# A change to a kernel

A Trainium2 kernel in raw Bass. Each change is traced through the code before it is run; then its result is given, and at the end why.

## The inputs

From the reference program:

~~~python
kernel_name = 'mk_dlrm_tower_d1_rec_r8_b0b5d6'
~~~

The reference program's inputs, by name, type and shape:

~~~text
dense_ctx: float32 [2048, 16]
ids: int32 [2048, 27]
tbl_0: float32 [1250, 128]
tbl_1: float32 [125000, 128]
tbl_2: float32 [12500, 128]
tbl_3: float32 [1000, 128]
tbl_4: float32 [1250, 128]
tbl_5: float32 [1000, 128]
tbl_6: float32 [1250, 128]
tbl_7: float32 [1250, 128]
tbl_8: float32 [1250, 128]
tbl_9: float32 [1250, 128]
tbl_10: float32 [12500, 128]
tbl_11: float32 [1250, 128]
tbl_12: float32 [1250, 128]
tbl_13: float32 [1250, 128]
tbl_14: float32 [12500, 128]
tbl_15: float32 [12500, 128]
tbl_16: float32 [12500, 128]
tbl_17: float32 [1000, 128]
tbl_18: float32 [12500, 128]
tbl_19: float32 [12500, 128]
tbl_20: float32 [1250, 128]
tbl_21: float32 [1000, 128]
tbl_22: float32 [12500, 128]
tbl_23: float32 [1250, 128]
tbl_24: float32 [1000, 128]
tbl_25: float32 [1250, 128]
tbl_26: float32 [1250, 128]
W_top1: float32 [367, 512]
b_top1: float32 [512]
W_top2: float32 [512, 256]
b_top2: float32 [256]
W_top3: float32 [256, 1]
~~~

## The kernel

This version passes the check below.

~~~python
from contextlib import ExitStack
import numpy as np
import concourse.bass as bass
from concourse import mybir
F32 = mybir.dt.float32
F32R = mybir.dt.float32r
I32 = mybir.dt.int32
U32 = mybir.dt.uint32
ALU = mybir.AluOpType
ACT = mybir.ActivationFunctionType
P = 128
BATCH = 2048
FEATURES = 27
DIM = 128
DENSE = 16
VOCAB = [1250, 125000, 12500, 1000, 1250, 1000, 1250, 1250, 1250, 1250, 12500, 1250, 1250, 1250,
         12500, 12500, 12500, 1000, 12500, 12500, 1250, 1000, 12500, 1250, 1000, 1250, 1250]
HIDDEN1, HIDDEN2 = 512, 256
N_HOT = [10] * 8
MOST_HOT, LEAST_HOT = max(N_HOT), min(N_HOT)
HOT = sorted(range(FEATURES), key=lambda f: (VOCAB[f], f))[:MOST_HOT]
COLD = [f for f in range(FEATURES) if f not in HOT] + HOT[LEAST_HOT:]
ORDER = COLD + HOT[:LEAST_HOT]
MOST_COLD = FEATURES - LEAST_HOT
CHUNKS_OF = [-(-VOCAB[f] // P) for f in HOT]
CHUNK_AT = [sum(CHUNKS_OF[:k]) for k in range(MOST_HOT)]
ALL_CHUNKS = sum(CHUNKS_OF)
MAX_CHUNKS = max(CHUNKS_OF)
WIDTHS = sorted(set(CHUNKS_OF))
TILES = BATCH // P
GROUP_TILES = 2
COLS = GROUP_TILES * P
GROUPS = TILES // GROUP_TILES
STRIPS = 4
STRIP = P // STRIPS
PAIR_COLS = FEATURES - 1
BANK_ROWS = 16
PAIR_BANKS = COLS // (STRIPS * BANK_ROWS)
TILE_BANKS = PAIR_BANKS // GROUP_TILES
FILL_RING = 4
IDS_RING = 6
ONE_HOT_RING = 20
RAW_SLOTS = 4
WARM = 10
def hot_fills(g):
    return [(k, min(2, N_HOT[g] - k)) for k in range(0, N_HOT[g], 2)]
def cold_fills(g):
    n = FEATURES - N_HOT[g]
    return [(c, min(4, n - c)) for c in range(0, n, 4)]
def order():
    steps = []
    for g in range(GROUPS):
        hot = [("hot", g, j) for j in range(len(hot_fills(g)))]
        cold = [[("cold", g, t, j) for j in range(len(cold_fills(g)))] for t in range(GROUP_TILES)]
        if g == 0:
            steps += hot[:3] + cold[0] + hot[3:] + [("pairs", g, 0)] + cold[1][:2] + [("pairs", g, 1)] + cold[1][2:]
        else:
            b = g - 1
            steps += [hot[0]] + ([("layer3", b - 1)] if b > 0 else [])
            steps += [("pairs", b, 2), hot[1], ("pairs", b, 3), hot[2]] + cold[0][:2] + [hot[3]] + cold[0][2:4]
            steps += hot[4:] + cold[0][4:] + [("layer1", b), ("pairs", g, 0)] + cold[1][:2]
            steps += [("layer2", b, 0), ("pairs", g, 1)] + cold[1][2:] + [("layer2", b, 1)]
    return steps + [("pairs", GROUPS - 1, 2), ("layer3", GROUPS - 2), ("pairs", GROUPS - 1, 3)]
STEPS = order()
def numbered(*kinds):
    return {step: n for n, step in enumerate(s for s in STEPS if s[0] in kinds)}
FILL = numbered("hot", "cold")
HOT_FILL = numbered("hot")
COLD_FILL = numbered("cold")
BANK = numbered("pairs")
NEXT_HOT = {a: b for a, b in zip(list(HOT_FILL), list(HOT_FILL)[1:])}
def halves(k):
    n = CHUNKS_OF[k]
    return (0, n // 2), (n // 2, n)
def one_hot_parts():
    found, chunk = {}, 0
    for step in HOT_FILL:
        k0, n = hot_fills(step[1])[step[2]]
        for k in range(k0, k0 + n):
            for half, (c0, c1) in enumerate(halves(k)):
                found[step, k, half] = len(found), chunk
                chunk += c1 - c0
    return found
PARTS = one_hot_parts()
PART_ENDS = [first + halves(k)[half][1] - halves(k)[half][0] for (_, k, half), (_, first) in PARTS.items()]
def runs_of(step):
    k0, n = hot_fills(step[1])[step[2]]
    widths = CHUNKS_OF[k0:k0 + n]
    return [(w, widths.index(w), widths.index(w) + widths.count(w)) for w in sorted(set(widths))]
def localised_through(n):
    return sum(len(runs_of(step)) for step in list(HOT_FILL)[:n + 1])
def parts_through(step):
    return max(number for (s, _, _), (number, _) in PARTS.items() if s == step) + 1
def parts_in_the_way(end):
    return sum(1 for last in ([0] + PART_ENDS)[:-1] if last < end - ONE_HOT_RING)
PAIRS = FEATURES * (FEATURES - 1) // 2
CHUNKS = -(-(PAIRS + DENSE) // P)
HIGH = FEATURES - STRIPS * CHUNKS
LOW_SLOTS = -(-(HIGH - 1) // STRIPS)
SLOTS = LOW_SLOTS + CHUNKS
K2 = HIDDEN1 // P
M2 = HIDDEN2 // P
MOVES = HIGH - 1
def place(i):
    strip = (i - 1) % STRIPS
    return strip, SLOTS - len(range(strip, PAIR_COLS, STRIPS)) + (i - 1) // STRIPS
def homes():
    filled = {i: i for i in range(HIGH, FEATURES)}
    found = {}
    def put(name, n, high):
        strip, slot = place(high)
        found[name] = strip, slot - LOW_SLOTS, filled[high]
        filled[high] += n
    put(0, DENSE, STRIP - DENSE)
    for low in reversed(range(1, HIGH)):
        put(low, low, min(filled, key=lambda i: (filled[i], i)))
    assert all(PAIR_COLS <= n <= STRIP for n in filled.values())
    return found
HOMES = homes()
ALL_LOWS = list(range(1, HIGH)) + [0]
def lows_of(chunk):
    return [low for low in ALL_LOWS if HOMES[low][1] == chunk]
LAST_ORDER = [2, 1, 0]
POOL_LAST_0, SP_LAST_0 = lows_of(0)[:2], lows_of(0)[2:]
def contraction_rows():
    def pair(i, j):
        hi, lo = max(ORDER[i], ORDER[j]), min(ORDER[i], ORDER[j])
        return hi * (hi - 1) // 2 + lo
    rows = [None] * (CHUNKS * P)
    for i in range(1, FEATURES):
        if i < HIGH:
            strip, chunk, first = HOMES[i]
        else:
            strip, chunk, first = place(i)[0], place(i)[1] - LOW_SLOTS, 0
        at = chunk * P + STRIP * strip + first
        rows[at:at + i] = [pair(i, j) for j in range(i)]
    strip, chunk, first = HOMES[0]
    at = chunk * P + STRIP * strip + first
    rows[at:at + DENSE] = range(PAIRS, PAIRS + DENSE)
    return rows
def wait_count(engine, semaphore, count):
    if count > 0:
        engine.wait_ge(semaphore, count)
def build(nc, ids, ids_hot, tables, dense, w1, w2, vectors_dram, out):
    with ExitStack() as ctx:
        def sb(name, shape, dtype=F32):
            return ctx.enter_context(nc.sbuf_tensor(name, shape, dtype))
        def sem(name):
            return ctx.enter_context(nc.semaphore(name))
        ids_sb = sb("ids_sb", [P, TILES * FEATURES], I32)
        rows = sb("rows", [P, GROUP_TILES, MOST_COLD, DIM])
        hot_ids = sb("hot_ids", [P, IDS_RING, 2 * COLS], I32)
        table_hi = sb("table_hi", [P, ALL_CHUNKS, DIM], F32R)
        table_lo = sb("table_lo", [P, ALL_CHUNKS, DIM], F32R)
        one_hot = sb("one_hot", [P, ONE_HOT_RING, COLS], F32R)
        first_row_int = sb("first_row_int", [P, len(WIDTHS)], I32)
        first_row = sb("first_row", [P, len(WIDTHS)])
        ident = sb("ident", [P, P])
        et = sb("et", [P, COLS, FEATURES])
        w1_sb = sb("w1_sb", [P, CHUNKS, HIDDEN1])
        w2_sb = sb("w2_sb", [P, K2, HIDDEN2])
        vectors = sb("vectors", [P, K2 + 2 * M2])
        b1_sb, b2_sb, w3_sb = vectors[:, 0:K2], vectors[:, K2:K2 + M2], vectors[:, K2 + M2:K2 + 2 * M2]
        y_row = sb("y_row", [1, COLS])
        work = sb("work", [P, max(SLOTS + K2 + M2, (RAW_SLOTS - 1) * MAX_CHUNKS * DIM // COLS), COLS])
        pair_cols = work[:, 0:SLOTS, :]
        low_cols, zt = work[:, 0:LOW_SLOTS, :], work[:, LOW_SLOTS:SLOTS, :]
        h1, h2 = work[:, SLOTS:SLOTS + K2, :], work[:, SLOTS + K2:SLOTS + K2 + M2, :]
        work_flat = work[:, :, :].rearrange("p a b -> p (a b)")
        raw = [work_flat[:, s * MAX_CHUNKS * DIM:(s + 1) * MAX_CHUNKS * DIM] for s in range(RAW_SLOTS - 1)]
        raw.append(w1_sb[:, :, :].rearrange("p a b -> p (a b)"))
        fill_ps = [ctx.enter_context(nc.psum_tensor(f"fill_ps{i}", [P, 512], F32)) for i in range(FILL_RING)]
        pair_ps = [ctx.enter_context(nc.psum_tensor(f"pair_ps{i}", [P, 512], F32)) for i in range(2)]
        mlp_ps = [ctx.enter_context(nc.psum_tensor(f"mlp_ps{i}", [P, 512], F32)) for i in range(2)]
        y_ps = mlp_ps[0][0:1, COLS:2 * COLS]
        first_ids_in = sem("first_ids_in")
        ids_in = sem("ids_in")
        rows_in = [[sem(f"rows_in{t}_{j}") for j in range(-(-MOST_COLD // 4))] for t in range(GROUP_TILES)]
        hot_ids_in = [sem(f"hot_ids_in{s}") for s in range(IDS_RING)]
        raw_in = [sem(f"raw_in{s}") for s in range(RAW_SLOTS)]
        hi_made = sem("hi_made")
        lo_made = sem("lo_made")
        hot_made = sem("hot_made")
        hot_used = sem("hot_used")
        consts = sem("consts")
        ident_ok = sem("ident_ok")
        first_row_ok = sem("first_row_ok")
        hot_ids_local = sem("hot_ids_local")
        cold_full = sem("cold_full")
        fill_moved = sem("fill_moved")
        pair_full = sem("pair_full")
        pair_moved_v = sem("pair_moved_v")
        pair_moved_a = sem("pair_moved_a")
        zt_clear = sem("zt_clear")
        z_in = sem("z_in")
        z_last_in = [sem(f"z_last_in{c}") for c in range(CHUNKS)]
        dense_in = sem("dense_in")
        w_in = sem("w_in")
        h1_full = sem("h1_full")
        h1_done = sem("h1_done")
        h2_full = sem("h2_full")
        h2_done = sem("h2_done")
        y_full = sem("y_full")
        y_done = sem("y_done")
        stored = sem("stored")
        N_W = 3
        LAST = GROUPS - 1
        block = ctx.enter_context(nc.Block())
        def complete_zt(engine, g, lows, landed):
            engine.wait_ge(pair_moved_v, (g + 1) * PAIR_BANKS)
            engine.wait_ge(pair_moved_a, (g + 1) * PAIR_BANKS)
            for low in lows:
                strip, chunk, first = HOMES[low]
                row = STRIP * strip + first
                if low == 0:
                    engine.dma_start(zt[row:row + DENSE, chunk, :],
                                     dense[:, g * COLS:(g + 1) * COLS]).then_inc(dense_in, 16)
                else:
                    from_row, slot = STRIP * place(low)[0], place(low)[1]
                    engine.dma_start(zt[row:row + low, chunk, :],
                                     low_cols[from_row:from_row + low, slot, :]).then_inc(landed, 16)
        def gathered(g, t, j):
            return 16 * sum(cold_fills(i)[j][1] for i in range(g + 1) if j < len(cold_fills(i)))
        def mlp_psum(m):
            return mlp_ps[m // 2][:, (m % 2) * COLS:(m % 2 + 1) * COLS]
        def raw_table(k):
            return raw[k % RAW_SLOTS][:, 0:CHUNKS_OF[k] * DIM].rearrange("p (c d) -> p c d", d=DIM)
        def load_hot_ids(engine, step):
            _, g, j = step
            k0, n = hot_fills(g)[j]
            slot = HOT_FILL[step] % IDS_RING
            engine.dma_start(hot_ids[:, slot, 0:n * COLS],
                             ids_hot[g, k0 * COLS:(k0 + n) * COLS].partition_broadcast(P)
                             ).then_inc(hot_ids_in[slot], 16)
        def move_pairs(engine, g, bank, strips, moved, copy):
            engine.wait_ge(pair_full, BANK["pairs", g, bank] + 1)
            for s in strips:
                frm = pair_ps[bank % 2][STRIP * s:STRIP * s + PAIR_COLS, 0:BANK_ROWS * PAIR_COLS].rearrange(
                    "p (r g) -> p g r", r=BANK_ROWS)
                at = bank // TILE_BANKS * P + s * STRIP + bank % TILE_BANKS * BANK_ROWS
                for q in range(STRIPS):
                    last = copy(pair_cols[STRIP * q:STRIP * q + PAIR_COLS, place(q + 1)[1]:, at:at + BANK_ROWS],
                                frm[:, q::STRIPS, :])
            last.then_inc(moved, 1)
        @block.sync
        def _(sp):
            def load_table(k):
                wait_count(sp, lo_made, k - RAW_SLOTS + 1)
                sp.dma_start(raw[k % RAW_SLOTS][:, 0:CHUNKS_OF[k] * DIM],
                             tables[HOT[k]].rearrange("(p c) d -> p (c d)", p=P)).then_inc(raw_in[k % RAW_SLOTS], 16)
            sp.dma_start(ids_sb[:, 0:FEATURES], ids[:, 0:FEATURES]).then_inc(first_ids_in, 16)
            for k in range(3):
                load_table(k)
            sp.dma_start(ids_sb[:, FEATURES:], ids[:, FEATURES:]).then_inc(ids_in, 16)
            for k in range(3, MOST_HOT):
                load_table(k)
            def store(g):
                sp.wait_ge(y_done, g + 1)
                sp.dma_start(out[0:1, g * COLS:(g + 1) * COLS], y_row[0:1, :]).then_inc(stored, 16)
            fills = list(HOT_FILL)
            for step in STEPS:
                if step[0] == "hot" and HOT_FILL[step] + IDS_RING < len(fills):
                    sp.wait_ge(hot_made, parts_through(step))
                    load_hot_ids(sp, fills[HOT_FILL[step] + IDS_RING])
                elif step[0] == "pairs" and step[2] == PAIR_BANKS - 1 and step[1] < LAST:
                    complete_zt(sp, step[1], ALL_LOWS, z_in)
                elif step[0] == "layer3":
                    store(step[1])
            complete_zt(sp, LAST, lows_of(2), z_last_in[2])
            complete_zt(sp, LAST, SP_LAST_0, z_in)
            store(LAST)
            sp.wait_ge(stored, 16 * GROUPS)
        @block.gpsimd
        def _(pool):
            for n, width in enumerate(WIDTHS):
                nc.gpsimd.iota(first_row_int[:, n:n + 1], pattern=[[0, 1]], base=0,
                               channel_multiplier=width).then_inc(consts, 1)
            nc.gpsimd.memset(ident[:, :], 0.0).then_inc(ident_ok, 1)
            pool.wait_ge(ident_ok, 1)
            nc.gpsimd.affine_select(out=ident[:, :], in_=ident[:, :], compare_op=ALU.not_equal, fill=1.0, base=0,
                                    pattern=[[-1, P]], channel_multiplier=1).then_inc(ident_ok, 1)
            pool.wait_ge(first_ids_in, 16)
            for g in range(GROUPS):
                for t in range(GROUP_TILES):
                    tile = g * GROUP_TILES + t
                    if tile == 1:
                        pool.wait_ge(ids_in, 16)
                    for j, (c0, n) in enumerate(cold_fills(g)):
                        if g > 0:
                            freed = ("cold", g - 1, t, min(j, len(cold_fills(g - 1)) - 1))
                            pool.wait_ge(cold_full, COLD_FILL[freed] + 1)
                        for c in range(c0, c0 + n):
                            f = COLD[c]
                            nc.gpsimd.indirect_dma_start(
                                out=rows[:, t, c, :], out_offset=None, in_=tables[f],
                                in_offset=bass.IndirectOffsetOnAxis(
                                    ap=ids_sb[:, tile * FEATURES + f:tile * FEATURES + f + 1].bitcast(U32), axis=0),
                            ).then_inc(rows_in[t][j], 16)
            complete_zt(pool, LAST, lows_of(1), z_last_in[1])
            complete_zt(pool, LAST, POOL_LAST_0, z_last_in[0])
        @block.tensor
        def _(pe):
            def fill_bank(step):
                n = FILL[step]
                wait_count(pe, fill_moved, n + 1 - FILL_RING)
                return fill_ps[n % FILL_RING]
            def transposes(step):
                _, g, t, j = step
                c0, n = cold_fills(g)[j]
                pe.wait_ge(rows_in[t][j], gathered(g, t, j))
                bank = fill_bank(step)
                for c in range(n):
                    last = nc.tensor.transpose(bank[:, c * P:(c + 1) * P], rows[:, t, c0 + c, :], ident[:, :])
                last.then_inc(cold_full, 1)
            def look_up(step):
                _, g, j = step
                k0, n = hot_fills(g)[j]
                bank = fill_bank(step)
                for k in range(k0, k0 + n):
                    if all(N_HOT[i] <= k for i in range(g)):
                        pe.wait_ge(hi_made, k + 1)
                        pe.wait_ge(lo_made, k + 1)
                    to = bank[:, (k - k0) * COLS:(k - k0 + 1) * COLS]
                    for half, (c0, c1) in enumerate(halves(k)):
                        part, first = PARTS[step, k, half]
                        pe.wait_ge(hot_made, part + 1)
                        for c in range(c0, c1):
                            hot = one_hot[:, (first + c - c0) % ONE_HOT_RING, :]
                            nc.tensor.matmul(to, table_hi[:, CHUNK_AT[k] + c, :], hot, start=(c == 0), stop=False)
                            last = nc.tensor.matmul(to, table_lo[:, CHUNK_AT[k] + c, :], hot,
                                                    start=False, stop=(c == CHUNKS_OF[k] - 1))
                        last.then_inc(hot_used, 1)
            def row_pairs(step):
                _, g, bank = step
                t = bank // TILE_BANKS
                if bank % TILE_BANKS == 0:
                    pe.wait_ge(fill_moved, 1 + max(FILL["cold", g, t, len(cold_fills(g)) - 1],
                                                   FILL["hot", g, len(hot_fills(g)) - 1]))
                wait_count(pe, pair_moved_v, BANK[step] - 1)
                wait_count(pe, pair_moved_a, BANK[step] - 1)
                for r in range(BANK_ROWS):
                    for s in range(STRIPS):
                        row = t * P + s * STRIP + bank % TILE_BANKS * BANK_ROWS + r
                        last = nc.tensor.matmul(
                            pair_ps[bank % 2][32 * s:32 * s + PAIR_COLS, r * PAIR_COLS:(r + 1) * PAIR_COLS],
                            et[:, row, 0:FEATURES - 1], et[:, row, 1:FEATURES], start=True, stop=True)
                last.then_inc(pair_full, 1)
            def layer1(g):
                if g == 0:
                    pe.wait_ge(w_in, 16 * N_W)
                pe.wait_ge(z_in, (g + 1) * (16 * MOVES))
                pe.wait_ge(dense_in, (g + 1) * 16)
                wait_count(pe, y_done, g)
                for m in range(K2):
                    for c in range(CHUNKS):
                        last = nc.tensor.matmul(mlp_psum(m), w1_sb[:, c, m * P:(m + 1) * P], zt[:, c, :],
                                                start=(c == 0), stop=(c == CHUNKS - 1))
                    if m % 2 == 1:
                        last.then_inc(h1_full, 1)
            def layer1_last():
                pe.wait_ge(fill_moved, len(FILL))
                for c in LAST_ORDER:
                    pe.wait_ge(z_last_in[c], 16 * len(lows_of(c) if c else POOL_LAST_0))
                    if c == 0:
                        pe.wait_ge(z_in, LAST * (16 * MOVES) + 16 * (len(SP_LAST_0) - 1))
                        pe.wait_ge(dense_in, 16 * GROUPS)
                    for m in range(K2):
                        last = nc.tensor.matmul(fill_ps[m][:, 0:COLS], w1_sb[:, c, m * P:(m + 1) * P], zt[:, c, :],
                                                start=(c == LAST_ORDER[0]), stop=(c == LAST_ORDER[-1]))
                        if c == LAST_ORDER[-1]:
                            last.then_inc(h1_full, 1)
            def layer2(g, m):
                for c in range(K2):
                    if m == 0:
                        done = c if g == LAST else max(c, 1)
                        pe.wait_ge(h1_done, g * K2 + done + 1)
                    last = nc.tensor.matmul(mlp_ps[m][:, 0:COLS], w2_sb[:, c, m * P:(m + 1) * P], h1[:, c, :],
                                            start=(c == 0), stop=(c == K2 - 1))
                last.then_inc(h2_full, 1)
            def layer3(g):
                for c in range(M2):
                    pe.wait_ge(h2_done, g * M2 + c + 1)
                    last = nc.tensor.matmul(y_ps, w3_sb[:, c:c + 1], h2[:, c, :],
                                            start=(c == 0), stop=(c == M2 - 1))
                last.then_inc(y_full, 1)
            pe.wait_ge(ident_ok, 2)
            for step in STEPS:
                if step[0] == "hot":
                    look_up(step)
                elif step[0] == "cold":
                    transposes(step)
                elif step[0] == "pairs":
                    row_pairs(step)
                elif step[0] == "layer1":
                    layer1(step[1])
                elif step[0] == "layer2":
                    layer2(step[1], step[2])
                else:
                    layer3(step[1])
            for _ in range(WARM):
                nc.tensor.matmul(mlp_ps[1][:, 0:COLS], w2_sb[:, 0, 0:P], h1[:, 0, :], start=True, stop=True)
            layer1_last()
            pe.wait_ge(y_done, LAST)
            for m in range(M2):
                layer2(LAST, m)
            layer3(LAST)
        @block.scalar
        def _(act):
            for step in list(HOT_FILL)[:IDS_RING]:
                load_hot_ids(act, step)
            def load_weights():
                act.wait_ge(lo_made, MOST_HOT)
                act.dma_start(w1_sb[:, :, :], w1.rearrange("(c p) n -> p c n", p=P)).then_inc(w_in, 16)
                act.dma_start(w2_sb[:, :, :], w2.rearrange("(c p) n -> p c n", p=P)).then_inc(w_in, 16)
                act.dma_start(vectors[:, :], vectors_dram).then_inc(w_in, 16)
            def make_high(k):
                act.wait_ge(raw_in[k % RAW_SLOTS], 16 * (k // RAW_SLOTS + 1))
                nc.scalar.copy(table_hi[:, CHUNK_AT[k]:CHUNK_AT[k] + CHUNKS_OF[k], :],
                               raw_table(k)).then_inc(hi_made, 1)
            def move_cold(step):
                _, g, t, j = step
                c0, n = cold_fills(g)[j]
                act.wait_ge(cold_full, COLD_FILL[step] + 1)
                nc.scalar.copy(et[:, t * P:(t + 1) * P, c0:c0 + n].rearrange("p r f -> p f r"),
                               fill_ps[FILL[step] % FILL_RING][:, 0:n * P].rearrange("p (f r) -> p f r", f=n)
                               ).then_inc(fill_moved, 1)
            def move_hot(step):
                _, g, j = step
                k0, n = hot_fills(g)[j]
                slot = ORDER.index(HOT[k0])
                if j == 0:
                    wait_count(act, pair_full, g * PAIR_BANKS)
                act.wait_ge(hot_used, parts_through(step))
                nc.scalar.copy(et[:, :, slot:slot + n].rearrange("p r f -> p f r"),
                               fill_ps[FILL[step] % FILL_RING][:, 0:n * COLS].rearrange("p (f r) -> p f r", f=n)
                               ).then_inc(fill_moved, 1)
            def relu1(g, m):
                last = g == LAST
                act.wait_ge(h1_full, g * (K2 // 2) + (m if last else m // 2) + 1)
                nc.scalar.activation(h1[:, m, :], fill_ps[m][:, 0:COLS] if last else mlp_psum(m), ACT.Relu,
                                     bias=b1_sb[:, m:m + 1]).then_inc(h1_done, 1)
            def relu2(g, m):
                act.wait_ge(h2_full, g * M2 + m + 1)
                nc.scalar.activation(h2[:, m, :], mlp_ps[m][:, 0:COLS], ACT.Relu,
                                     bias=b2_sb[:, m:m + 1]).then_inc(h2_done, 1)
            def pairs(step):
                _, g, bank = step
                if bank == 0:
                    if g == 0:
                        act.wait_ge(zt_clear, 1)
                    wait_count(act, z_in, g * (16 * MOVES))
                move_pairs(act, g, bank, (2, 3), pair_moved_a, nc.scalar.copy)
            early = []
            for k in range(4):
                make_high(k)
            for step in STEPS:
                if step[0] == "hot":
                    if step[1] == 0:
                        for k in range(2 * step[2] + 4, min(2 * step[2] + 6, MOST_HOT)):
                            make_high(k)
                    if step[1] > 0 and step[2] < 2:
                        early.append(step)
                        continue
                    move_hot(step)
                    if step == ("hot", 0, len(hot_fills(0)) - 1):
                        load_weights()
                elif step[0] == "cold":
                    move_cold(step)
                elif step[0] == "pairs":
                    pairs(step)
                    if step[2] == PAIR_BANKS - 1:
                        for filled in early:
                            move_hot(filled)
                        early = []
                elif step[0] == "layer1":
                    if step[1] == 0:
                        act.wait_ge(w_in, 16 * N_W)
                    for m in range(K2):
                        relu1(step[1], m)
                elif step[0] == "layer2":
                    relu2(step[1], step[2])
            for m in range(K2):
                relu1(LAST, m)
            for m in range(M2):
                relu2(LAST, m)
        @block.vector
        def _(dve):
            dve.wait_ge(consts, len(WIDTHS))
            nc.vector.tensor_copy(first_row[:, :], first_row_int[:, :]).then_inc(first_row_ok, 1)
            dve.wait_ge(first_row_ok, 1)
            def make_low(k):
                c0, c1 = CHUNK_AT[k], CHUNK_AT[k] + CHUNKS_OF[k]
                dve.wait_ge(raw_in[k % RAW_SLOTS], 16 * (k // RAW_SLOTS + 1))
                dve.wait_ge(hi_made, k + 1)
                nc.vector.tensor_tensor(table_lo[:, c0:c1, :], raw_table(k), table_hi[:, c0:c1, :].bitcast(F32),
                                        ALU.subtract).then_inc(lo_made, 1)
            def localise_ids(step):
                slot = HOT_FILL[step] % IDS_RING
                dve.wait_ge(hot_ids_in[slot], 16 * (HOT_FILL[step] // IDS_RING + 1))
                for width, k0, k1 in runs_of(step):
                    ids = hot_ids[:, slot, k0 * COLS:k1 * COLS]
                    n = WIDTHS.index(width)
                    nc.vector.tensor_scalar(ids.bitcast(F32), ids, first_row[:, n:n + 1], None, ALU.subtract
                                            ).then_inc(hot_ids_local, 1)
            def make_one_hots(step, k):
                slot = HOT_FILL[step] % IDS_RING
                k0 = hot_fills(step[1])[step[2]][0]
                ids = hot_ids[:, slot, (k - k0) * COLS:(k - k0 + 1) * COLS].bitcast(F32)
                dve.wait_ge(hot_ids_local, localised_through(HOT_FILL[step]))
                for half, (c0, c1) in enumerate(halves(k)):
                    part, first = PARTS[step, k, half]
                    wait_count(dve, hot_used, parts_in_the_way(first + c1 - c0))
                    for c in range(c0, c1):
                        last = nc.vector.tensor_scalar(one_hot[:, (first + c - c0) % ONE_HOT_RING, :], ids,
                                                       float(c), None, ALU.is_equal)
                    last.then_inc(hot_made, 1)
            def output(g):
                dve.wait_ge(y_full, g + 1)
                wait_count(dve, stored, 16 * g)
                nc.vector.tensor_copy(y_row[0:1, :], y_ps).then_inc(y_done, 1)
            def tables_of(step):
                k0, n = hot_fills(step[1])[step[2]]
                return range(k0, k0 + n)
            localise_ids(("hot", 0, 0))
            for step in HOT_FILL:
                if step[1] == 0:
                    for k in tables_of(step):
                        make_low(k)
                        make_one_hots(step, k)
                        if k == tables_of(step)[0]:
                            localise_ids(NEXT_HOT[step])
            dve.wait_ge(lo_made, MOST_HOT)
            nc.vector.memset(zt, 0.0).then_inc(zt_clear, 1)
            dve.wait_ge(zt_clear, 1)
            for step in STEPS:
                if step[0] == "hot" and NEXT_HOT.get(step, ("hot", 0, 0))[1] > 0:
                    following = NEXT_HOT[step]
                    for k in tables_of(following):
                        make_one_hots(following, k)
                        if k == tables_of(following)[0] and following in NEXT_HOT:
                            localise_ids(NEXT_HOT[following])
                elif step[0] == "pairs":
                    _, g, bank = step
                    if bank == 0:
                        wait_count(dve, z_in, g * (16 * MOVES))
                    move_pairs(dve, g, bank, (0, 1), pair_moved_v, nc.vector.tensor_copy)
                elif step[0] == "layer3":
                    output(step[1])
            output(LAST)
def kernel(**inputs):
    import concourse.bacc as bacc
    from concourse.bass_utils import run_bass_kernel_spmd
    nc = bacc.Bacc("TRN2", target_bir_lowering=False, num_devices=1)
    arrays = {}
    def dram(name, array):
        array = np.ascontiguousarray(array)
        arrays[name] = array
        return nc.dram_tensor(name, array.shape, mybir.dt.from_np(array.dtype), kind="ExternalInput").ap()
    def by_tile(columns):
        n = columns.shape[1]
        return columns.reshape(P, TILES, n).transpose(2, 1, 0).reshape(n, BATCH)
    ids_np = np.asarray(inputs["ids"])
    hot_np = by_tile(ids_np[:, HOT]).reshape(MOST_HOT, GROUPS, COLS).transpose(1, 0, 2).reshape(GROUPS, MOST_HOT * COLS)
    ids = dram("ids_d", ids_np.reshape(P, TILES * FEATURES))
    ids_hot = dram("ids_hot_d", hot_np)
    tables = []
    for f in range(FEATURES):
        rows = np.asarray(inputs[f"tbl_{f}"])
        if f in HOT:
            rows = np.concatenate([rows, np.zeros((-len(rows) % P, DIM), rows.dtype)])
        tables.append(dram(f"tbl_{f}_d", rows))
    dense = dram("dense_d", by_tile(np.asarray(inputs["dense_ctx"])))
    w1_np = np.zeros((CHUNKS * P, HIDDEN1), np.float32)
    for row, source in enumerate(contraction_rows()):
        if source is not None:
            w1_np[row] = inputs["W_top1"][source]
    w1 = dram("w1_d", w1_np)
    w2 = dram("w2_d", inputs["W_top2"])
    vectors = dram("vectors_d", np.concatenate(
        [np.asarray(inputs[name]).reshape(-1, P).T for name in ("b_top1", "b_top2", "W_top3")], axis=1))
    out = nc.dram_tensor("out_d", (1, BATCH), F32, kind="ExternalOutput").ap()
    build(nc, ids, ids_hot, tables, dense, w1, w2, vectors, out)
    result = run_bass_kernel_spmd(nc, [arrays], core_ids=[0])
    return np.ascontiguousarray(result.results[0]["out_d"].reshape(TILES, P).T).reshape(BATCH, 1)
~~~

## The check

Each version is built for the chip and then run in the instruction-level simulator with its race detector on. The run must end, and the outputs must be finite and agree with the reference within bounds. A version can fail by a data race, a semaphore race, a deadlock, NaN or inf, wrong values, a read of memory that it has not written, or a refusal by the build. The simulator fills memory that was never written with NaN and refuses most reads of bytes that still belong to an earlier tile.

## Change 1, to the kernel above

~~~diff
--- before.py
+++ after.py
@@ -31,6 +31,7 @@
 GROUP_TILES = 2
 COLS = GROUP_TILES * P
 GROUPS = TILES // GROUP_TILES
+LAST = GROUPS - 1
 STRIPS = 4
 STRIP = P // STRIPS
 PAIR_COLS = FEATURES - 1
@@ -41,7 +42,6 @@
 IDS_RING = 6
 ONE_HOT_RING = 20
 RAW_SLOTS = 4
-WARM = 10
 def hot_fills(g):
     return [(k, min(2, N_HOT[g] - k)) for k in range(0, N_HOT[g], 2)]
 def cold_fills(g):
@@ -59,8 +59,10 @@
             steps += [hot[0]] + ([("layer3", b - 1)] if b > 0 else [])
             steps += [("pairs", b, 2), hot[1], ("pairs", b, 3), hot[2]] + cold[0][:2] + [hot[3]] + cold[0][2:4]
             steps += hot[4:] + cold[0][4:] + [("layer1", b), ("pairs", g, 0)] + cold[1][:2]
-            steps += [("layer2", b, 0), ("pairs", g, 1)] + cold[1][2:] + [("layer2", b, 1)]
-    return steps + [("pairs", GROUPS - 1, 2), ("layer3", GROUPS - 2), ("pairs", GROUPS - 1, 3)]
+            steps += [("layer2", b, 0), ("pairs", g, 1)] + cold[1][2:]
+            if g < LAST:
+                steps.append(("layer2", b, 1))
+    return steps + [("pairs", LAST, 2), ("layer2", LAST - 1, 1), ("pairs", LAST, 3), ("layer3", LAST - 1)]
 STEPS = order()
 def numbered(*kinds):
     return {step: n for n, step in enumerate(s for s in STEPS if s[0] in kinds)}
@@ -69,6 +71,13 @@
 COLD_FILL = numbered("cold")
 BANK = numbered("pairs")
 NEXT_HOT = {a: b for a, b in zip(list(HOT_FILL), list(HOT_FILL)[1:])}
+def strips_of(engine, g, bank):
+    alone = {("dve", 1): range(STRIPS), ("act", 1): range(0)} if g == LAST else {
+        ("act", 2): range(STRIPS), ("dve", 2): range(0)}
+    shared = range(2) if engine == "dve" else range(2, STRIPS)
+    return tuple(alone.get((engine, bank), shared))
+def moved_through(engine, number):
+    return sum(1 for _, g, bank in list(BANK)[:max(number, 0)] if strips_of(engine, g, bank))
 def halves(k):
     n = CHUNKS_OF[k]
     return (0, n // 2), (n // 2, n)
@@ -100,7 +109,7 @@
 SLOTS = LOW_SLOTS + CHUNKS
 K2 = HIDDEN1 // P
 M2 = HIDDEN2 // P
-MOVES = HIGH - 1
+Z_MOVES = HIGH
 def place(i):
     strip = (i - 1) % STRIPS
     return strip, SLOTS - len(range(strip, PAIR_COLS, STRIPS)) + (i - 1) // STRIPS
@@ -118,10 +127,9 @@
     return found
 HOMES = homes()
 ALL_LOWS = list(range(1, HIGH)) + [0]
-def lows_of(chunk):
-    return [low for low in ALL_LOWS if HOMES[low][1] == chunk]
-LAST_ORDER = [2, 1, 0]
-POOL_LAST_0, SP_LAST_0 = lows_of(0)[:2], lows_of(0)[2:]
+def lows_by(engine, t):
+    movers = (("sp", "pool"), ("sp", "pool", "act"))[t]
+    return ALL_LOWS[movers.index(engine)::len(movers)]
 def contraction_rows():
     def pair(i, j):
         hi, lo = max(ORDER[i], ORDER[j]), min(ORDER[i], ORDER[j])
@@ -172,7 +180,7 @@
         fill_ps = [ctx.enter_context(nc.psum_tensor(f"fill_ps{i}", [P, 512], F32)) for i in range(FILL_RING)]
         pair_ps = [ctx.enter_context(nc.psum_tensor(f"pair_ps{i}", [P, 512], F32)) for i in range(2)]
         mlp_ps = [ctx.enter_context(nc.psum_tensor(f"mlp_ps{i}", [P, 512], F32)) for i in range(2)]
-        y_ps = mlp_ps[0][0:1, COLS:2 * COLS]
+        y_ps = [mlp_ps[0][STRIP * t:STRIP * t + 1, COLS:COLS + P] for t in range(GROUP_TILES)]
         first_ids_in = sem("first_ids_in")
         ids_in = sem("ids_in")
         rows_in = [[sem(f"rows_in{t}_{j}") for j in range(-(-MOST_COLD // 4))] for t in range(GROUP_TILES)]
@@ -193,8 +201,8 @@
         pair_moved_a = sem("pair_moved_a")
         zt_clear = sem("zt_clear")
         z_in = sem("z_in")
-        z_last_in = [sem(f"z_last_in{c}") for c in range(CHUNKS)]
-        dense_in = sem("dense_in")
+        z_last_in = [sem(f"z_last_in{t}") for t in range(GROUP_TILES)]
+        z_last_by_pool = [sem(f"z_last_by_pool{t}") for t in range(GROUP_TILES)]
         w_in = sem("w_in")
         h1_full = sem("h1_full")
         h1_done = sem("h1_done")
@@ -203,22 +211,23 @@
         y_full = sem("y_full")
         y_done = sem("y_done")
         stored = sem("stored")
-        N_W = 3
-        LAST = GROUPS - 1
+        N_W = CHUNKS + 3
         block = ctx.enter_context(nc.Block())
-        def complete_zt(engine, g, lows, landed):
-            engine.wait_ge(pair_moved_v, (g + 1) * PAIR_BANKS)
-            engine.wait_ge(pair_moved_a, (g + 1) * PAIR_BANKS)
+        def wait_moved(engine, number):
+            wait_count(engine, pair_moved_v, moved_through("dve", number))
+            wait_count(engine, pair_moved_a, moved_through("act", number))
+        def complete_zt(engine, g, c0, c1, lows, landed):
+            wait_moved(engine, BANK["pairs", g, c1 // (COLS // PAIR_BANKS) - 1] + 1)
             for low in lows:
                 strip, chunk, first = HOMES[low]
                 row = STRIP * strip + first
                 if low == 0:
-                    engine.dma_start(zt[row:row + DENSE, chunk, :],
-                                     dense[:, g * COLS:(g + 1) * COLS]).then_inc(dense_in, 16)
+                    engine.dma_start(zt[row:row + DENSE, chunk, c0:c1],
+                                     dense[:, g * COLS + c0:g * COLS + c1]).then_inc(landed, 16)
                 else:
                     from_row, slot = STRIP * place(low)[0], place(low)[1]
-                    engine.dma_start(zt[row:row + low, chunk, :],
-                                     low_cols[from_row:from_row + low, slot, :]).then_inc(landed, 16)
+                    engine.dma_start(zt[row:row + low, chunk, c0:c1],
+                                     low_cols[from_row:from_row + low, slot, c0:c1]).then_inc(landed, 16)
         def gathered(g, t, j):
             return 16 * sum(cold_fills(i)[j][1] for i in range(g + 1) if j < len(cold_fills(i)))
         def mlp_psum(m):
@@ -233,6 +242,8 @@
                              ids_hot[g, k0 * COLS:(k0 + n) * COLS].partition_broadcast(P)
                              ).then_inc(hot_ids_in[slot], 16)
         def move_pairs(engine, g, bank, strips, moved, copy):
+            if not strips:
+                return
             engine.wait_ge(pair_full, BANK["pairs", g, bank] + 1)
             for s in strips:
                 frm = pair_ps[bank % 2][STRIP * s:STRIP * s + PAIR_COLS, 0:BANK_ROWS * PAIR_COLS].rearrange(
@@ -255,7 +266,7 @@
             for k in range(3, MOST_HOT):
                 load_table(k)
             def store(g):
-                sp.wait_ge(y_done, g + 1)
+                sp.wait_ge(y_done, g + (GROUP_TILES if g == LAST else 1))
                 sp.dma_start(out[0:1, g * COLS:(g + 1) * COLS], y_row[0:1, :]).then_inc(stored, 16)
             fills = list(HOT_FILL)
             for step in STEPS:
@@ -263,11 +274,13 @@
                     sp.wait_ge(hot_made, parts_through(step))
                     load_hot_ids(sp, fills[HOT_FILL[step] + IDS_RING])
                 elif step[0] == "pairs" and step[2] == PAIR_BANKS - 1 and step[1] < LAST:
-                    complete_zt(sp, step[1], ALL_LOWS, z_in)
+                    complete_zt(sp, step[1], 0, COLS, ALL_LOWS, z_in)
+                elif step == ("pairs", LAST, 1):
+                    complete_zt(sp, LAST, 0, P, lows_by("sp", 0), z_last_in[0])
+                elif step == ("pairs", LAST, PAIR_BANKS - 1):
+                    complete_zt(sp, LAST, P, COLS, lows_by("sp", 1), z_last_in[1])
                 elif step[0] == "layer3":
                     store(step[1])
-            complete_zt(sp, LAST, lows_of(2), z_last_in[2])
-            complete_zt(sp, LAST, SP_LAST_0, z_in)
             store(LAST)
             sp.wait_ge(stored, 16 * GROUPS)
         @block.gpsimd
@@ -296,8 +309,8 @@
                                 in_offset=bass.IndirectOffsetOnAxis(
                                     ap=ids_sb[:, tile * FEATURES + f:tile * FEATURES + f + 1].bitcast(U32), axis=0),
                             ).then_inc(rows_in[t][j], 16)
-            complete_zt(pool, LAST, lows_of(1), z_last_in[1])
-            complete_zt(pool, LAST, POOL_LAST_0, z_last_in[0])
+            complete_zt(pool, LAST, 0, P, lows_by("pool", 0), z_last_by_pool[0])
+            complete_zt(pool, LAST, P, COLS, lows_by("pool", 1), z_last_by_pool[1])
         @block.tensor
         def _(pe):
             def fill_bank(step):
@@ -336,8 +349,7 @@
                 if bank % TILE_BANKS == 0:
                     pe.wait_ge(fill_moved, 1 + max(FILL["cold", g, t, len(cold_fills(g)) - 1],
                                                    FILL["hot", g, len(hot_fills(g)) - 1]))
-                wait_count(pe, pair_moved_v, BANK[step] - 1)
-                wait_count(pe, pair_moved_a, BANK[step] - 1)
+                wait_moved(pe, BANK[step] - 1)
                 for r in range(BANK_ROWS):
                     for s in range(STRIPS):
                         row = t * P + s * STRIP + bank % TILE_BANKS * BANK_ROWS + r
@@ -348,8 +360,7 @@
             def layer1(g):
                 if g == 0:
                     pe.wait_ge(w_in, 16 * N_W)
-                pe.wait_ge(z_in, (g + 1) * (16 * MOVES))
-                pe.wait_ge(dense_in, (g + 1) * 16)
+                pe.wait_ge(z_in, (g + 1) * (16 * Z_MOVES))
                 wait_count(pe, y_done, g)
                 for m in range(K2):
                     for c in range(CHUNKS):
@@ -357,30 +368,40 @@
                                                 start=(c == 0), stop=(c == CHUNKS - 1))
                     if m % 2 == 1:
                         last.then_inc(h1_full, 1)
-            def layer1_last():
-                pe.wait_ge(fill_moved, len(FILL))
-                for c in LAST_ORDER:
-                    pe.wait_ge(z_last_in[c], 16 * len(lows_of(c) if c else POOL_LAST_0))
-                    if c == 0:
-                        pe.wait_ge(z_in, LAST * (16 * MOVES) + 16 * (len(SP_LAST_0) - 1))
-                        pe.wait_ge(dense_in, 16 * GROUPS)
-                    for m in range(K2):
-                        last = nc.tensor.matmul(fill_ps[m][:, 0:COLS], w1_sb[:, c, m * P:(m + 1) * P], zt[:, c, :],
-                                                start=(c == LAST_ORDER[0]), stop=(c == LAST_ORDER[-1]))
-                        if c == LAST_ORDER[-1]:
-                            last.then_inc(h1_full, 1)
+            def layer1_last(t):
+                pe.wait_ge(z_last_in[t], 16 * (Z_MOVES - len(lows_by("pool", t))))
+                pe.wait_ge(z_last_by_pool[t], 16 * len(lows_by("pool", t)))
+                for m in range(K2):
+                    for c in range(CHUNKS):
+                        last = nc.tensor.matmul(fill_ps[m][:, t * P:(t + 1) * P], w1_sb[:, c, m * P:(m + 1) * P],
+                                                zt[:, c, t * P:(t + 1) * P], start=(c == 0), stop=(c == CHUNKS - 1))
+                    last.then_inc(h1_full, 1)
             def layer2(g, m):
                 for c in range(K2):
                     if m == 0:
-                        done = c if g == LAST else max(c, 1)
-                        pe.wait_ge(h1_done, g * K2 + done + 1)
+                        pe.wait_ge(h1_done, g * K2 + max(c, 1) + 1)
                     last = nc.tensor.matmul(mlp_ps[m][:, 0:COLS], w2_sb[:, c, m * P:(m + 1) * P], h1[:, c, :],
                                             start=(c == 0), stop=(c == K2 - 1))
                 last.then_inc(h2_full, 1)
+            def layer2_last(t):
+                for m in range(M2):
+                    for c in range(K2):
+                        if m == 0:
+                            pe.wait_ge(h1_done, (LAST + t) * K2 + c + 1)
+                        last = nc.tensor.matmul(mlp_ps[m][:, t * P:(t + 1) * P], w2_sb[:, c, m * P:(m + 1) * P],
+                                                h1[:, c, t * P:(t + 1) * P], start=(c == 0), stop=(c == K2 - 1))
+                    last.then_inc(h2_full, 1)
             def layer3(g):
                 for c in range(M2):
                     pe.wait_ge(h2_done, g * M2 + c + 1)
-                    last = nc.tensor.matmul(y_ps, w3_sb[:, c:c + 1], h2[:, c, :],
+                    for t in range(GROUP_TILES):
+                        last = nc.tensor.matmul(y_ps[t], w3_sb[:, c:c + 1], h2[:, c, t * P:(t + 1) * P],
+                                                start=(c == 0), stop=(c == M2 - 1))
+                last.then_inc(y_full, 1)
+            def layer3_last(t):
+                for c in range(M2):
+                    pe.wait_ge(h2_done, (LAST + t) * M2 + c + 1)
+                    last = nc.tensor.matmul(y_ps[t], w3_sb[:, c:c + 1], h2[:, c, t * P:(t + 1) * P],
                                             start=(c == 0), stop=(c == M2 - 1))
                 last.then_inc(y_full, 1)
             pe.wait_ge(ident_ok, 2)
@@ -397,22 +418,29 @@
                     layer2(step[1], step[2])
                 else:
                     layer3(step[1])
-            for _ in range(WARM):
-                nc.tensor.matmul(mlp_ps[1][:, 0:COLS], w2_sb[:, 0, 0:P], h1[:, 0, :], start=True, stop=True)
-            layer1_last()
+            pe.wait_ge(fill_moved, len(FILL))
+            layer1_last(0)
+            layer2_last(0)
+            layer1_last(1)
             pe.wait_ge(y_done, LAST)
-            for m in range(M2):
-                layer2(LAST, m)
-            layer3(LAST)
+            layer3_last(0)
+            layer2_last(1)
+            layer3_last(1)
         @block.scalar
         def _(act):
             for step in list(HOT_FILL)[:IDS_RING]:
                 load_hot_ids(act, step)
-            def load_weights():
-                act.wait_ge(lo_made, MOST_HOT)
-                act.dma_start(w1_sb[:, :, :], w1.rearrange("(c p) n -> p c n", p=P)).then_inc(w_in, 16)
-                act.dma_start(w2_sb[:, :, :], w2.rearrange("(c p) n -> p c n", p=P)).then_inc(w_in, 16)
-                act.dma_start(vectors[:, :], vectors_dram).then_inc(w_in, 16)
+            def load_weights(step):
+                if step[0] == "cold" and step[1:3] == (0, 1) and step[3] < CHUNKS:
+                    c = step[3]
+                    act.wait_ge(lo_made, MOST_HOT)
+                    act.dma_start(w1_sb[:, c, :], w1[c * P:(c + 1) * P, :]).then_inc(w_in, 16)
+                elif step in (("hot", 1, 2), ("hot", 1, 3)):
+                    c = K2 // 2 * (step[2] - 2)
+                    act.dma_start(w2_sb[:, c:c + K2 // 2, :], w2[c * P:(c + K2 // 2) * P, :].rearrange(
+                        "(c p) n -> p c n", p=P)).then_inc(w_in, 16)
+                    if c == 0:
+                        act.dma_start(vectors[:, :], vectors_dram).then_inc(w_in, 16)
             def make_high(k):
                 act.wait_ge(raw_in[k % RAW_SLOTS], 16 * (k // RAW_SLOTS + 1))
                 nc.scalar.copy(table_hi[:, CHUNK_AT[k]:CHUNK_AT[k] + CHUNKS_OF[k], :],
@@ -435,21 +463,27 @@
                                fill_ps[FILL[step] % FILL_RING][:, 0:n * COLS].rearrange("p (f r) -> p f r", f=n)
                                ).then_inc(fill_moved, 1)
             def relu1(g, m):
-                last = g == LAST
-                act.wait_ge(h1_full, g * (K2 // 2) + (m if last else m // 2) + 1)
-                nc.scalar.activation(h1[:, m, :], fill_ps[m][:, 0:COLS] if last else mlp_psum(m), ACT.Relu,
+                act.wait_ge(h1_full, g * (K2 // 2) + m // 2 + 1)
+                nc.scalar.activation(h1[:, m, :], mlp_psum(m), ACT.Relu, bias=b1_sb[:, m:m + 1]).then_inc(h1_done, 1)
+            def relu1_last(t, m):
+                act.wait_ge(h1_full, LAST * (K2 // 2) + t * K2 + m + 1)
+                nc.scalar.activation(h1[:, m, t * P:(t + 1) * P], fill_ps[m][:, t * P:(t + 1) * P], ACT.Relu,
                                      bias=b1_sb[:, m:m + 1]).then_inc(h1_done, 1)
             def relu2(g, m):
                 act.wait_ge(h2_full, g * M2 + m + 1)
                 nc.scalar.activation(h2[:, m, :], mlp_ps[m][:, 0:COLS], ACT.Relu,
+                                     bias=b2_sb[:, m:m + 1]).then_inc(h2_done, 1)
+            def relu2_last(t, m):
+                act.wait_ge(h2_full, (LAST + t) * M2 + m + 1)
+                nc.scalar.activation(h2[:, m, t * P:(t + 1) * P], mlp_ps[m][:, t * P:(t + 1) * P], ACT.Relu,
                                      bias=b2_sb[:, m:m + 1]).then_inc(h2_done, 1)
             def pairs(step):
                 _, g, bank = step
                 if bank == 0:
                     if g == 0:
                         act.wait_ge(zt_clear, 1)
-                    wait_count(act, z_in, g * (16 * MOVES))
-                move_pairs(act, g, bank, (2, 3), pair_moved_a, nc.scalar.copy)
+                    wait_count(act, z_in, g * (16 * Z_MOVES))
+                move_pairs(act, g, bank, strips_of("act", g, bank), pair_moved_a, nc.scalar.copy)
             early = []
             for k in range(4):
                 make_high(k)
@@ -462,10 +496,10 @@
                         early.append(step)
                         continue
                     move_hot(step)
-                    if step == ("hot", 0, len(hot_fills(0)) - 1):
-                        load_weights()
+                    load_weights(step)
                 elif step[0] == "cold":
                     move_cold(step)
+                    load_weights(step)
                 elif step[0] == "pairs":
                     pairs(step)
                     if step[2] == PAIR_BANKS - 1:
@@ -479,10 +513,15 @@
                         relu1(step[1], m)
                 elif step[0] == "layer2":
                     relu2(step[1], step[2])
+            complete_zt(act, LAST, P, COLS, lows_by("act", 1), z_last_in[1])
             for m in range(K2):
-                relu1(LAST, m)
+                relu1_last(0, m)
             for m in range(M2):
-                relu2(LAST, m)
+                relu2_last(0, m)
+            for m in range(K2):
+                relu1_last(1, m)
+            for m in range(M2):
+                relu2_last(1, m)
         @block.vector
         def _(dve):
             dve.wait_ge(consts, len(WIDTHS))
@@ -517,7 +556,11 @@
             def output(g):
                 dve.wait_ge(y_full, g + 1)
                 wait_count(dve, stored, 16 * g)
-                nc.vector.tensor_copy(y_row[0:1, :], y_ps).then_inc(y_done, 1)
+                nc.vector.tensor_copy(y_row[0:1, 0:P], y_ps[0])
+                nc.vector.tensor_copy(y_row[0:1, P:COLS], y_ps[1]).then_inc(y_done, 1)
+            def output_last(t):
+                dve.wait_ge(y_full, LAST + t + 1)
+                nc.vector.tensor_copy(y_row[0:1, t * P:(t + 1) * P], y_ps[t]).then_inc(y_done, 1)
             def tables_of(step):
                 k0, n = hot_fills(step[1])[step[2]]
                 return range(k0, k0 + n)
@@ -542,11 +585,13 @@
                 elif step[0] == "pairs":
                     _, g, bank = step
                     if bank == 0:
-                        wait_count(dve, z_in, g * (16 * MOVES))
-                    move_pairs(dve, g, bank, (0, 1), pair_moved_v, nc.vector.tensor_copy)
-                elif step[0] == "layer3":
-                    output(step[1])
-            output(LAST)
+                        wait_count(dve, z_in, g * (16 * Z_MOVES))
+                    move_pairs(dve, g, bank, strips_of("dve", g, bank), pair_moved_v, nc.vector.tensor_copy)
+                    if bank == PAIR_BANKS - 1 and g > 0:
+                        output(g - 1)
+            dve.wait_ge(stored, 16 * LAST)
+            for t in range(GROUP_TILES):
+                output_last(t)
 def kernel(**inputs):
     import concourse.bacc as bacc
     from concourse.bass_utils import run_bass_kernel_spmd
~~~

### Trace

1. Hunks in order.
 - `LAST` becomes global and `WARM` goes.
 - `order()` moves `("layer2", 6, 1)` between `("pairs", 7, 2)` and `("pairs", 7, 3)`; `layer3(6)` comes last.
 - `strips_of` and `moved_through` give some pair banks wholly to one engine (`pair_ps`, `pair_moved_v/a`).
 - `MOVES` (14) becomes `Z_MOVES` (15). `lows_by` splits the last moves by tile and queue.
 - `y_ps` becomes two slices of `mlp_ps[0]`, at partitions 0 and 32, columns 256:384.
 - Semaphores: `z_last_in` per tile, new `z_last_by_pool`, `dense_in` gone, `N_W` 6.
 - `complete_zt` takes columns; SP, Pool and ACT call it.
 - PE: `layer1_last(t)`, `layer2_last(t)`, split `layer3`, `layer3_last(t)`, and a later `y_done` wait.
 - ACT: split weight loads, `relu1_last`, `relu2_last`.
 - DVE: `output` moves after bank 3, and `output_last` is new.

2. Constants: GROUPS 8, COLS 256, PAIR_BANKS 4, CHUNKS 3, HIGH 15, LOW_SLOTS 4, SLOTS 7, K2 4, M2 2, 17 cold features in 5 fills, 10 hot in 5. `ALL_LOWS` has 15 entries. Z_MOVES 15 = 14 moves + dense, so `z_in` reaches 240 per group. `layer1(g)` waits (g+1)*240 and bank 0 of group g waits g*240. The old separate dense wait is covered.

3. Can pair banks be overwritten early? Groups 0–6: DVE moves banks 0, 1, 3, ACT all four. Group 7: DVE all four, ACT 0, 2, 3. For (0,2), number 2, `wait_moved(pe, 1)` asks dve 1, act 1, which is bank (0,0). For (1,0), number 4, it asks for the first three: dve 2, act 3, so ACT's sole move of bank 2 is finished. For (7,3), number 31, it asks for 30: dve 21+2=23, act 28+1=29. This covers (7,1), moved by DVE alone. Closed by `wait_moved(pe, BANK[step] - 1)`. A skipped engine increments nothing and is not counted.

4. Last `zt` completion. `c1 // 64 - 1` is 1 for c1=128 and 3 for 256. Banks 0 and 1 give `at` = 0..127, banks 2 and 3 give 128..255, so tile 0 DMAs and later moves touch disjoint columns. Tile 0: SP 8, Pool 7; the waits are 16*8=128 and 112. Tile 1: SP 5, Pool 5, ACT 5; `z_last_in[1]` is waited at 160 = all ten of SP's and ACT's, so no partial count meets it. The Trainium skill's DMA page says only the full count shows landing; these are full totals. WAR against `layer1(6)` reading `zt`: the moves wait `pair_full` of banks that PE issues after it, and matmuls complete in program order.

5. Weights: w1 gives 3 increments at cold (0,1,0..2), w2 gives 2 and vectors 1 at hot (1,2) and (1,3), total 96 = 16*6. Both hot steps reach `load_weights`, since only `step[2] < 2` takes `continue`. They precede `layer1(0)` in STEPS. `w1_sb` is raw slot 3; `act.wait_ge(lo_made, MOST_HOT)` is met by DVE's opening loop, before `zt_clear`, which ACT already needed at pairs (0,0). No cycle.

6. Does delaying `output` deadlock? `layer3(g-1)` lies between hot (g+1,0) and pairs (g,2) on PE, and DVE outputs after pairs (g,3). SP sits in `store(g-1)` meanwhile, but has already loaded ids six fills ahead, and DVE before that output localises only through hot (g+1,3). PE `layer1(g)` waits `y_done` g after pairs (g,3). For g=7, DVE waits y_full 7, PE's `layer3(6)` follows pairs (7,3), and ACT's `relu2(6,1)` comes before its bank 3 move. SP runs `complete_zt` and then `store(6)`. Closed.

7. Final counters. h1_full is 14 after group 6; `relu1_last` waits 14+4t+m+1. h1_done is 28, then 32, 36. h2_done is 14, then 16, 18. y_full is 7, then 8, 9; y_done the same, and the last store waits 9. `y_row` is rewritten after `stored` 112. Values agree.

8. Split y groups: `y_ps[0]` and `y_ps[1]` are interleaved with both at start on c=0. The PSUM page of the Trainium skill makes a zero region bank × quadrant; partitions 0 and 32 are different quadrants, so neither start clears the other's bits. PE output at partition 32 is a legal column tile.

9. `fill_ps[m]`: `layer1_last(1)` writes columns 128:256 while ACT may read 0:128 of the same bank? `layer2_last(0)` waits h1_done 29..32 first, so all four tile 0 reads are over. Closed.

10. `mlp_ps[0]` has four users at the end: layer2 m=0, relu2 m=0, layer3 and the DVE copy. PE order: `layer3(6)`, `layer1_last(0)`, `layer2_last(0)`, `layer1_last(1)`, then `pe.wait_ge(y_done, LAST)`. DVE's `output(6)` reads `mlp_ps[0][0:1, 256:384]` after y_full 7. Is it ordered before `layer2_last(0)` writes `mlp_ps[0][:, 0:128]`? PE's waits in between are fill_moved, z_last_in[0], z_last_by_pool[0] (banks (7,0) and (7,1) only) and h1_done. None depends on `output(6)`. The y_done wait comes after the writes. Bytes are disjoint, but bank and quadrant 0 are shared.

11. Same question for tile 0's result. `layer3_last(0)` raises y_full to 8, and DVE's `output_last(0)` reads `mlp_ps[0][0:1, 256:384]`. PE's next is `layer2_last(1)`, whose m=0 writes `mlp_ps[0][:, 128:256]`, all quadrants. Its waits are h1_done 33..36, from ACT's `relu1_last(1, m)`, which depends on h1_full from `layer1_last(1)`, issued before `layer3_last(0)`. No wait on y_done 8 exists anywhere on PE. ACT can finish the first of these about when y_full rises, so the DVE read and the matmul write can be simultaneous. The skill's PSUM page says a TensorE write with a VectorE read on one bank × quadrant collides even on disjoint columns.

12. Is this consistent with the earlier ordering? The old code waited `y_done` LAST before `layer2(LAST, 0)`, and `layer2` keeps `max(c, 1)`, which waits for `relu1` of the upper half of `mlp_ps[0]` before writing the lower half. Bytes alone would not need that wait; bank separation does. The new tail drops this discipline for the y reads.

13. Remaining: `relu2_last(0, 0)` against `layer3_last(0)` is guarded by h2_done 15; `relu2_last(0, 1)` against `layer2_last(1)` by h2_done 16; `relu2_last(1, 0)` against `layer3_last(1)` by h2_done 17. `output_last(0)` reading quadrant 0 while `layer3_last(1)` writes quadrant 1 is separate.

14. Weighing: values, counters and progress hold. Two pairs of PE writes and DVE reads share `mlp_ps[0]` quadrant 0 with no order, that of step 11 being tight in time and that of step 10 loose. The forecast is a PSUM bank conflict reported as a race. The doubt is whether the detector judges by bank or by bytes.

Verdict before the run: it fails with a data race (chance of passing: 27 in 100).

### Result

The version failed with a data race.

~~~text
PsumBankConflict: PSUM bank conflict (core 0): PE WRITE(mlp_ps0) and the earlier DVE READ(mlp_ps0) both use PSUM bank 6, partitions 0-31, and nothing orders them: the earlier instruction is DVE instruction #1001 and engine PE is only synchronized with DVE instructions through #1000.
Prior Instruction I-7794 : DVE TensorCopy wait:S[stored]>=96 out=[dt.float32@y_row_set:[[256, 1], [1, 128]]] in=[dt.float32@mlp_ps0_set+256:[[512, 1], [1, 128]]] 
Current Instruction I-5659 :  PE Matmult wait:S[h1_done]>=29 out=[dt.float32@mlp_ps0_set:[[512, 128], [1, 128]]] in=[dt.float32@work_set+1792:[[3840, 128], [1, 128]], dt.float32@w2_sb_set:[[1024, 128], [1, 128]]] start_tensor_calc=True stop_tensor_calc=False tile_size=(128, 128) tile_position=(0, 0) 
~~~

## Trying a fix

Step 10 found this: PE's write is `layer2_last(0)`, waiting `h1_done` 29; DVE #1001 is `output(6)`'s first copy, waiting `stored` 96. The `y_done` wait must precede that write. Step 11's twin likewise needs `y_done` at `LAST + 1` before `layer2_last(1)`.

~~~diff
--- before.py
+++ after.py
@@ -421,8 +421,9 @@
             pe.wait_ge(fill_moved, len(FILL))
             layer1_last(0)
+            pe.wait_ge(y_done, LAST)
             layer2_last(0)
             layer1_last(1)
-            pe.wait_ge(y_done, LAST)
             layer3_last(0)
+            pe.wait_ge(y_done, LAST + 1)
             layer2_last(1)
             layer3_last(1)
~~~

`y_done` 7 follows both copies of `output(6)`, and `y_done` 8 follows `output_last(0)`, so both reads of `mlp_ps[0]` end before PE writes its quadrant 0 again. Neither wait closes a cycle: `layer3(6)` and `layer3_last(0)` are issued first, and SP's `store(6)` needs only `y_done` 7. Increments 8 and 9 each need a later `y_full`, so neither wait can meet an uncounted one. The remaining risk is a fault elsewhere that this report hid. Chance of passing: 88 in 100.

The patched version passed the check.

The run shows that the two waits together are enough for the check; the patched version was not run on a chip. The patch cures the fault: both DVE reads of quadrant 0 now end before PE's next write there. The first wait also orders a third read, the second copy of `output(6)` from `y_ps[1]` at partition 32, which shares quadrant 1 of the bank with the writes of `layer2_last(0)`. It gives up the overlap of `output(6)` with `layer2_last(0)` and `layer1_last(1)`, and of `output_last(0)` with `layer2_last(1)`. No run tested the second wait alone, so its need rests on the bank rule.

## Why change 1 failed

The deciding rule is stated by the message and by the PSUM page: bank and 32-partition quadrant count, not bytes. The first kernel waited for `y_done` 7 before `layer2(LAST, m)`, and had one undivided last output, so no matmul followed it.

By the page, overlapping accesses raise `PSUM_COLLISION` and the reader mostly gets wrong data, so on a chip the run could end with that error and wrong outputs. Chip: not run.

The trace in hindsight. The forecast before the first run was right, and step 10 decided it. Steps 10 and 14 were incomplete: `output(6)` also reads `y_ps[1]` in quadrant 1, which `layer2_last(0)` writes without order too.

The result settles step 14's doubt: the checker judges by bank and partitions, since the columns are disjoint. Step 14's "tight in time" and "loose" were guesses, and no run shows the timing.

Step 11's second pair, `output_last(0)` against `layer2_last(1)`, stood in the failing version but was not reached by the message. The patched version orders it with the wait for `y_done` at `LAST + 1`.

To carry over. When a change moves a wait, or splits or reorders work that touches PSUM, list for each bank and quadrant the accesses of different engines, reads and writes alike, and find the wait that orders each such pair, even where the columns are disjoint.
